# A change to a kernel

A Trainium2 kernel in raw Bass. Each change is traced through the code before it is run; then its result is given, and at the end why.

## The inputs

The reference program's inputs, by name, type and shape:

~~~text
r_dense_t: float32 [512, 256]
ids: int32 [512, 26]
tbl_0: float32 [1000, 64]
tbl_1: float32 [125000, 64]
tbl_2: float32 [1000, 64]
tbl_3: float32 [12500, 64]
tbl_4: float32 [12500, 64]
tbl_5: float32 [12500, 64]
tbl_6: float32 [1000, 64]
tbl_7: float32 [12500, 64]
tbl_8: float32 [1000, 64]
tbl_9: float32 [1250, 64]
tbl_10: float32 [125000, 64]
tbl_11: float32 [1250, 64]
tbl_12: float32 [1250, 64]
tbl_13: float32 [1000, 64]
tbl_14: float32 [1000, 64]
tbl_15: float32 [1250, 64]
tbl_16: float32 [1000, 64]
tbl_17: float32 [1250, 64]
tbl_18: float32 [125000, 64]
tbl_19: float32 [1000, 64]
tbl_20: float32 [1250, 64]
tbl_21: float32 [1000, 64]
tbl_22: float32 [12500, 64]
tbl_23: float32 [1000, 64]
tbl_24: float32 [1000, 64]
tbl_25: float32 [1000, 64]
W_top1: float32 [768, 512]
b_top1: float32 [512]
W_top2: float32 [512, 256]
b_top2: float32 [256]
W_top3: float32 [256, 1]
L0_rec_Wd: float32 [128, 256]
L0_rec_gd: float32 [128]
L0_rec_bd: float32 [128]
L0_rec_Ws: float32 [128, 64]
L0_rec_gs: float32 [128]
L0_rec_bs: float32 [128]
L0_rec_Wsi: float32 [32, 26]
L0_rec_gsi: float32 [32]
L0_rec_bsi: float32 [32]
L0_rec_Wl: float32 [512, 528]
L0_rec_gl: float32 [512]
L0_rec_bl: float32 [512]
~~~

## The kernel

This version passes the check below. Parts that the changes do not touch are left out, as marked.

~~~python
from contextlib import ExitStack
import numpy as np
import concourse.bass as bass
from concourse import mybir
ALU = mybir.AluOpType
ACT = mybir.ActivationFunctionType
AX = mybir.AxisListType
F32 = mybir.dt.float32
I32 = mybir.dt.int32
P = 128
VOCAB = [1000, 125000, 1000, 12500, 12500, 12500, 1000, 12500, 1000, 1250, 125000, 1250, 1250, 1000,
         1000, 1250, 1000, 1250, 125000, 1000, 1250, 1000, 12500, 1000, 1000, 1000]
NF = len(VOCAB)
D = 64
EW = 128
PR = 32
B = 512
CHUNKS = B // P
HALF = P // 2
TILES = HALF * NF // P
QUARTERS = 4
QB = HALF // QUARTERS
SLOTS = CHUNKS * QUARTERS
SPAN = 6
MAXD = 512
USED = 384
DENSE = 256
H1 = 512
H2 = 256
BANDS = 4
BAND = PR // BANDS
MOMENTS = PR + 2
KU = USED // P
KD = DENSE // P
EPS = 1e-5
def pair_pieces():
    pieces, at = [], 0
# ... lines 38 to 45 left out
PIECES = pair_pieces()
KZ = PIECES[-1][0] + 1
MOVES = 16 * (len(PIECES) + 1)
LAST_BY_SP = [piece for piece in PIECES if piece[0] % 2 == 0]
LAST_BY_ACT = [piece for piece in PIECES if piece[0] % 2 == 1]
def first_sample(t):
    return P * t // NF
def tiles_of(q):
    end = [-(-(q1 + 1) * QB * NF // P) for q1 in range(QUARTERS)]
    begin = end[q - 1] if q else 0
    return begin, end[q] - begin
def mix_parts(q):
    parts = []
    for t in range(TILES):
        lo = max(q * QB, first_sample(t))
        hi = min((q + 1) * QB, (P * (t + 1) - 1) // NF + 1)
        if lo < hi:
            parts.append((t, lo - first_sample(t), lo - q * QB, hi - lo))
    return parts
PACK = {}
# ... lines 66 to 69 left out
PACKED = max(end for _, end in PACK.values())
PAIR_PACK = {}
# ... lines 72 to 75 left out
PAIR_COLUMNS = max(end for _, end in PAIR_PACK.values())
def tower(nc, table, ids, offs, small, row_w, owner, dense_t, wd_t, pairs, wl, w1, w2, z_dram, s_dram, out):
    with ExitStack() as ctx:
        def sb(name, shape, dt=F32):
            return ctx.enter_context(nc.sbuf_tensor(name, shape, dt))
        def psum(name, shape):
            return ctx.enter_context(nc.psum_tensor(name, shape, F32))
        def sem(name):
            return ctx.enter_context(nc.semaphore(name))
        turn_ps = psum("turn_ps", [P, 512])
        quad_ps = psum("quad_ps", [P, 512])
        mix_ps = psum("mix_ps", [P, 512])
        dots_ps = psum("dots_ps", [P, 512])
        proj_ps = psum("proj_ps", [P, 2, 512])
        o_ps = psum("o_ps", [P, 512])
        o_turn_ps = psum("o_turn_ps", [P, 512])
        dense_ps = [o_ps[:], o_turn_ps[:], o_ps[:], o_turn_ps[:]]
        x_ps = dots_ps
        xsum_ps = dots_ps
        moment_ps = o_ps[0:MOMENTS, :]
        h1_ps = [quad_ps[:], mix_ps[:], turn_ps[:], proj_ps[:, 0, :]]
        h2_ps = [dots_ps[:], proj_ps[:, 1, :]]
        h2_last_ps = o_turn_ps
        y_ps = o_ps[:, 0:CHUNKS]
        ids_sb = sb("ids_sb", [P, CHUNKS * TILES * 2], I32)
        offs_sb = sb("offs_sb", [P, CHUNKS * TILES * 2], I32)
        rows_sb = sb("rows_sb", [P, CHUNKS * TILES * 2], I32)
        e_rows = sb("e_rows", [P, CHUNKS, TILES, 2 * D])
        e_unit = sb("e_unit", [P, TILES, 2 * D])
        e_cols = sb("e_cols", [P, 2, 4 * P])
        e_prod = sb("e_prod", [P, 4 * 2, D])
        var_n = sb("var_n", [P, 8])
        std_n = sb("std_n", [P, 8])
# ... lines 109 to 122 left out
        eye_sb, ws_sb, wsi_sb, gs_sb, gd_sb, bd_sb, gl_sb, bl_sb, b1_sb, b2_sb, w3_sb = (
            small_sb[:, begin:end] for begin, end in PACK.values())
# ... lines 125 to 159 left out
        w1_sb = sb("w1_sb", [P, KU + KD, H1])
        w2_sb = sb("w2_sb", [P, H1 // P, H2])
        o_sq = sb("o_sq", [P, MAXD])
        o_var = sb("o_var", [P, 1])
        o_std = sb("o_std", [P, 1])
        o_rstd = sb("o_rstd", [P, 1])
        o_unit = sb("o_unit", [P, USED])
        o_sb = sb("o_sb", [P, KU, B])
        h1_dense = sb("h1_dense", [P, H1 // P, B])
        h1_sb = sb("h1_sb", [P, H1 // P, B])
        h2_sb = sb("h2_sb", [P, H2 // P, B])
        y_out = sb("y_out", [P, CHUNKS])
        ids_in, small_in, mixw_in, dense_in = sem("ids_in"), sem("small_in"), sem("mixw_in"), sem("dense_in")
        w1_in, wl_in, w2_in, out_done = sem("w1_in"), sem("wl_in"), sem("w2_in"), sem("out_done")
        pairs_in, w1_dense_in = sem("pairs_in"), sem("w1_dense_in")
        gathered = [[sem(f"gathered{chunk}_{q}") for q in range(QUARTERS)] for chunk in range(CHUNKS)]
        rows_ready = sem("rows_ready")
        consts = sem("consts")
        prep_dve, prep_pe, prep_act = sem("prep_dve"), sem("prep_pe"), sem("prep_act")
        turned, cols_ready, quad_done, var_ready, std_ready, unit_ready = (
            sem(n) for n in ("turned", "cols_ready", "quad_done", "var_ready", "std_ready", "unit_ready"))
        mixed, f_ready, projected, sq_ready, ssq_ready, stdp_ready = (
            sem(n) for n in ("mixed", "f_ready", "projected", "sq_ready", "ssq_ready", "stdp_ready"))
        y_ready, x_placed, dotted, z_saved, z_moved = (
# ... lines 184 to 188 left out
        xsum_done, xsum_saved, pick_ready, moment_done, moment_saved, moment_ready = (
            sem(n) for n in ("xsum_done", "xsum_saved", "pick_ready", "moment_done", "moment_saved", "moment_ready"))
        o_done, osq_done, ostd_done, orstd_done, o_scaled, o_turned, o_saved, x_ready, moments_ready = (
            sem(n) for n in ("o_done", "osq_done", "ostd_done", "orstd_done", "o_scaled", "o_turned",
                             "o_saved", "x_ready", "moments_ready"))
        wl_summed, z_out = sem("wl_summed"), sem("z_out")
        dense_done, dense_saved, wl_mean_ready, wl_ready, h1_summed, o_saved_dve = (
            sem(n) for n in ("dense_done", "dense_saved", "wl_mean_ready", "wl_ready", "h1_summed", "o_saved_dve"))
        h1_done, h1_ready, h2_done, h2_ready, top_done, y_done = (
            sem(n) for n in ("h1_done", "h1_ready", "h2_done", "h2_ready", "top_done", "y_done"))
        block = ctx.enter_context(nc.Block())
        def place(s):
            return s // QUARTERS, s % QUARTERS
        def wait(eng, semaphore, count):
            if not isinstance(count, int) or count > 0:
                eng.wait_ge(semaphore, count)
        def is_last(chunk):
            return isinstance(chunk, int) and chunk == CHUNKS - 1
        def o_turned_to(chunk, j):
            if is_last(chunk) and j == KU - 1:
                return h1_ps[H1 // P - 1][:, 0:P]
            return o_turn_ps[:, P * j:P * (j + 1)]
        def read_piece(eng, chunk, pairs_on_rows, piece, semaphore):
            t, row, band, pair, number = piece
            eng.dma_start(pairs_on_rows[row:row + number, t, :, :],
                          z_dram[chunk, band, :, :].rearrange("(k p) (c g) -> (p c) k g", k=4, g=PR)[pair:pair + number, :, :]
                          ).then_inc(semaphore, 16)
        def read_moments(eng, chunk, semaphore):
            eng.dma_start(moments[0:PR, chunk, :, :], s_dram[chunk, :, :].rearrange("(k p) g -> p k g", k=4)
                          ).then_inc(semaphore, 16)
        @block.sync
        def _(sp):
            sp.dma_start(ids_sb[:], ids).then_inc(ids_in, 16)
            sp.dma_start(offs_sb[:], offs).then_inc(ids_in, 16)
            sp.dma_start(small_sb[:], small).then_inc(small_in, 16)
            sp.dma_start(wd_sb[:], wd_t).then_inc(dense_in, 16)
            sp.dma_start(dense_sb[:], dense_t).then_inc(dense_in, 16)
            sp.dma_start(w1_sb[:, KU:KU + KD, :], w1[:, KU:KU + KD, :]).then_inc(w1_dense_in, 16)
            sp.dma_start(row_w_sb[:], row_w).then_inc(mixw_in, 16)
            sp.dma_start(owner_sb[:], owner).then_inc(mixw_in, 16)
            sp.dma_start(pairs_sb[:], pairs).then_inc(pairs_in, 16)
            for q in range(3):
                sp.wait_ge(gathered[0][q], 32 * tiles_of(q)[1])
                begin, end = q * KZ // 3, (q + 1) * KZ // 3
                sp.dma_start(wl_sb[:, begin:end, :], wl[:, begin:end, :]).then_inc(wl_in, 16)
            sp.wait_ge(gathered[0][3], 32 * tiles_of(3)[1])
            sp.dma_start(w1_sb[:, 0:KU, :], w1[:, 0:KU, :]).then_inc(w1_in, 16)
            sp.dma_start(w2_sb[:], w2).then_inc(w2_in, 16)
            def write_z(chunk):
                sp.wait_ge(z_saved, chunk * QUARTERS + QUARTERS)
                mine = z_mine[:, bass.ds(chunk, 1), :, :]
                sp.dma_start(z_dram[bass.ds(chunk, 1), :, :, :].rearrange("s b p n -> p (s b) n"),
                             mine[:, :, 1:PR + 1, :].rearrange("p s (b c) g -> p (s b) (c g)", b=BANDS)).then_inc(z_out, 16)
                sp.dma_start(s_dram[bass.ds(chunk, 1), :, :].rearrange("s p g -> p (s g)"),
                             mine[:, :, 0, :].rearrange("p s g -> p (s g)")).then_inc(z_out, 16)
                sp.wait_ge(z_out, chunk * 32 + 32)
            def read_z(chunk):
                for piece in PIECES:
                    read_piece(sp, chunk, z_pairs, piece, z_moved)
                read_moments(sp, chunk, z_moved)
            write_z(0)
            read_z(0)
            for chunk in range(1, CHUNKS - 1):
                write_z(chunk)
                sp.wait_ge(o_done, chunk)
                sp.wait_ge(moments_ready, chunk)
                read_z(chunk)
            last = CHUNKS - 1
            sp.wait_ge(z_saved, SLOTS)
            sp.dma_start(z_dram[last, :, :, :].rearrange("b p n -> p b n"),
                         z_mine[:, last, 1:PR + 1, :].rearrange("p (b c) g -> p b (c g)", b=BANDS)).then_inc(z_last_out, 16)
            sp.wait_ge(z_last_out, 16)
            for piece in LAST_BY_SP:
                read_piece(sp, last, z_last, piece, z_last_in[piece[0]])
            sp.wait_ge(s_last_out, 16)
            read_moments(sp, last, s_last_in)
            sp.wait_ge(y_done, 1)
            sp.dma_start(out, y_out[:]).then_inc(out_done, 16)
            sp.wait_ge(out_done, 16)
        @block.gpsimd
        def _(pool):
            pool.memset(ones[:], 1.0).then_inc(consts, 1)
            pool.memset(eps[:], EPS).then_inc(consts, 1)
            pool.memset(gram[:], 0.0).then_inc(consts, 1)
            pool.memset(proj_w[:], 0.0).then_inc(consts, 1)
            pool.memset(feats[:, :, :, 0], 1.0).then_inc(consts, 1)
            pool.wait_ge(rows_ready, 1)
            def after_round(i):
                if i >= 1:
                    pool.wait_ge(dotted, i)
                elif i == 0:
                    pool.wait_ge(mixed, 1)
            for chunk in range(CHUNKS):
                for q in range(QUARTERS):
                    after_round(chunk * QUARTERS + q - 2)
                    t0, nt = tiles_of(q)
                    for t in range(t0, t0 + nt):
                        for ab in range(2):
                            col = (chunk * TILES + t) * 2 + ab
                            pool.indirect_dma_start(
                                out=e_rows[:, chunk, t, D * ab:D * (ab + 1)], out_offset=None, in_=table,
                                in_offset=bass.IndirectOffsetOnAxis(ap=rows_sb[:, col:col + 1], axis=0),
                            ).then_inc(gathered[chunk][q], 16)
        @block.tensor
        def _(pe):
# ... lines 294 to 296 left out
            pe.matmul(quad_ps[:, 0:PR], ones[0:NF, :], wsi_c[:], start=True, stop=True).then_inc(prep_pe, 1)
            pe.transpose(turn_ps[:, 0:D], ws_c[:], eye_sb[0:D, 0:D]).then_inc(prep_pe, 1)
            pe.wait_ge(prep_act, 2)
            pe.matmul(mix_ps[:, 0:D], ws_rows[:].rearrange("p a d -> p (a d)"), ws_rows[:, 0, :], start=True,
                      stop=True).then_inc(prep_pe, 1)
            pe.wait_ge(prep_act, 3)
            pe.transpose(o_turn_ps[0:D, 0:EW], ws_grows[:], eye_sb).then_inc(prep_pe, 1)
            pe.wait_ge(dense_in, 32)
            pe.wait_ge(prep_dve, 3)
            for j in range(KD):
                mm = pe.matmul(x_ps[:], wd_c[:, j, :], dense_sb[:, j, :], start=(j == 0), stop=(j == KD - 1))
            mm.then_inc(prep_pe, 1)
            def top_dense(j):
                if j >= 2:
                    pe.wait_ge(dense_saved, j - 1)
                for c in range(KD):
                    mm = pe.matmul(dense_ps[j], w1_sb[:, KU + c, P * j:P * (j + 1)], dense_sb[:, c, :],
                                   start=(c == 0), stop=(c == KD - 1))
                mm.then_inc(dense_done, 1)
            pe.wait_ge(w1_dense_in, 16)
            top_dense(0)
            pe.wait_ge(prep_act, 6)
            pe.matmul(proj_ps[:, 1, :], ones[:], x_sq[:], start=True, stop=True).then_inc(prep_pe, 1)
            def sum_x():
                pe.wait_ge(x_ready, 1)
                pe.matmul(xsum_ps[:], ones[:], x_sb[:], start=True, stop=True).then_inc(xsum_done, 1)
            def weigh_moments(first, number):
                pe.wait_ge(wl_in, 16 * 3)
                pe.wait_ge(pick_ready, 1)
                pe.wait_ge(dense_saved, H1 // P)
                for c in range(first, first + number):
                    mm = pe.matmul(moment_ps, pick[:, c, :], wl_sb[:, c, :], start=(c == 0), stop=(c == KZ - 1))
                if first + number == KZ:
                    mm.then_inc(moment_done, 1)
            def turn(s):
                chunk, q = place(s)
                t0, nt = tiles_of(q)
                pe.wait_ge(gathered[chunk][q], 32 * nt)
                wait(pe, cols_ready, s)
                for t in range(nt):
                    mm = pe.transpose(turn_ps[:, P * t:P * (t + 1)], e_rows[:, chunk, t0 + t, :], eye_sb)
                mm.then_inc(turned, 1)
            def mix(s):
                _, q = place(s)
                pe.wait_ge(unit_ready, s + 1)
                wait(pe, f_ready, 2 * s)
                for n, (t, lo, at, number) in enumerate(mix_parts(q)):
                    mm = pe.matmul(mix_ps[:, PR * at:PR * (at + number)], e_unit[:, t, :],
                                   mixw_sb[:, t, lo:lo + number, :].rearrange("k b p -> k (b p)"),
                                   start=(n == 0), stop=(n == len(mix_parts(q)) - 1), skip_group_check=True)
                mm.then_inc(mixed, 1)
            def quad(s):
                _, q = place(s)
                _, nt = tiles_of(q)
                pe.wait_ge(cols_ready, s + 1)
                wait(pe, var_ready, s)
                for t in range(nt):
                    mm = pe.matmul(quad_ps[:, P * t:P * (t + 1)], e_cols[:, q % 2, P * t:P * (t + 1)], gram[:],
                                   start=True, stop=True)
                mm.then_inc(quad_done, 1)
            def dots(s):
                _, q = place(s)
                if s == 0:
                    pe.wait_ge(xsum_saved, 1)
                pe.wait_ge(y_ready, 2 * s + 2)
                pe.wait_ge(x_placed, s + 1)
                wait(pe, z_saved, s)
                for g in range(2 * QB // 4):
                    for k in range(4):
                        f = feats[:, q % 2, 4 * g + k, :]
                        mm = pe.matmul(dots_ps[PR * k:PR * (k + 1), (PR + 1) * g:(PR + 1) * (g + 1)], f[:, 2:PR + 2],
                                       f[:, 0:PR + 1], start=True, stop=True)
                mm.then_inc(dotted, 1)
            def project(s, ab):
                _, q = place(s)
                wait(pe, y_ready, 2 * s - 1 + ab)
                pe.wait_ge(f_ready, 2 * s + ab + 1)
                pe.matmul(proj_ps[:, ab, :], proj_w[:], f_sb[:, q % 2, ab, :], start=True,
                          stop=True).then_inc(projected, 1)
            def linear(chunk, part=range(KZ + 1)):
                pe.wait_ge(wl_ready, KZ)
                pe.wait_ge(moment_ready, 1)
                wait(pe, o_scaled, chunk)
                if not is_last(chunk):
                    pe.wait_ge(z_moved, chunk * MOVES + MOVES)
                pairs_on_rows, moments_on_rows = (z_last, moment_last) if is_last(chunk) else (z_pairs, moment_cols)
                for c in part:
                    if is_last(chunk) and c < KZ:
                        pe.wait_ge(z_last_in[c], 16 * sum(piece[0] == c for piece in PIECES))
                    if c < KZ:
                        pe.matmul(o_ps[:], pairs_on_rows[:, c, :, :].rearrange("p k g -> p (k g)"), wl_sb[:, c, :],
                                  start=(c == 0), stop=False)
                    else:
                        pe.wait_ge(moments_ready, chunk + 1)
                        pe.matmul(o_ps[:], moments_on_rows[:], moment_w[:], start=False, stop=True).then_inc(o_done, 1)
            def turn_o(chunk):
                pe.wait_ge(o_scaled, chunk + 1)
                wait(pe, o_saved, chunk)
                if is_last(chunk):
                    pe.wait_ge(h1_summed, H1 // P)
                for j in range(KU):
                    mm = pe.transpose(o_turned_to(chunk, j), o_unit[:, P * j:P * (j + 1)], eye_sb)
                mm.then_inc(o_turned, 1)
            def top_1(j, first, number):
                for c in range(KU):
                    mm = pe.matmul(h1_ps[j][:, P * first:P * (first + number)], w1_sb[:, c, P * j:P * (j + 1)],
                                   o_sb[:, c, P * first:P * (first + number)], start=(c == 0), stop=(c == KU - 1))
                return mm
            for i in range(SLOTS - 1):
                turn(i)
                if i >= 1:
                    project(i - 1, 0)
                quad(i)
                if i >= 1:
                    project(i - 1, 1)
                mix(i)
                if i == 1:
                    sum_x()
                if i < 3:
                    top_dense(i + 1)
                if i == 3:
                    weigh_moments(0, 3)
                if i == 4:
                    weigh_moments(3, KZ - 3)
                if i in (6, 10):
                    linear(i // 4 - 1, range(0, 3))
                if i in (7, 11):
                    linear(i // 4 - 1, range(3, KZ + 1))
                if i in (9, 13):
                    turn_o(i // 4 - 2)
                if i == SLOTS - 2:
                    linear(CHUNKS - 2, range(0, 4))
                    project(i, 0)
                    project(i, 1)
                if i >= 1:
                    dots(i - 1)
            last = SLOTS - 1
            turn(last)
            quad(last)
            linear(CHUNKS - 2, range(4, KZ + 1))
            mix(last)
            dots(last - 1)
            project(last, 0)
            project(last, 1)
            pe.wait_ge(w1_in, 16)
            pe.wait_ge(o_saved, CHUNKS - 2)
            pe.wait_ge(var_ready, SLOTS)
            pe.wait_ge(cols_ready, SLOTS)
            top_1(0, 0, CHUNKS - 2)
            turn_o(CHUNKS - 2)
            top_1(1, 0, CHUNKS - 2)
            top_1(2, 0, CHUNKS - 2)
            dots(last)
            pe.wait_ge(o_saved, CHUNKS - 1)
            for j in range(3):
                top_1(j, CHUNKS - 2, 1).then_inc(h1_done, 1)
            top_1(3, 0, CHUNKS - 1).then_inc(h1_done, 1)
            def top_2(first, number, turn, part=range(H1 // P)):
                for c in part:
                    pe.wait_ge(h1_ready, H1 // P * turn + c + 1)
                    for j in range(H2 // P):
                        to = (h2_last_ps[:, P * j:P * (j + 1)] if turn else h2_ps[j][:, P * first:P * (first + number)])
                        mm = pe.matmul(to, w2_sb[:, c, P * j:P * (j + 1)],
                                       h1_sb[:, c, P * first:P * (first + number)],
                                       start=(c == 0 and not (turn and j)),
                                       stop=(c == H1 // P - 1), skip_group_check=True)
                        if c == H1 // P - 1:
                            mm.then_inc(h2_done, 1)
            def top_3(first, number, turn):
                pe.wait_ge(h2_ready, H2 // P * (turn + 1))
                for chunk in range(first, first + number):
                    for c in range(H2 // P):
                        mm = pe.matmul(y_ps[:, chunk:chunk + 1], h2_sb[:, c, P * chunk:P * (chunk + 1)], w3_sb[:, c:c + 1],
                                       start=(c == 0), stop=(c == H2 // P - 1))
                return mm
            pe.wait_ge(w2_in, 16)
            pe.wait_ge(z_saved, SLOTS)
            top_2(0, CHUNKS - 1, 0, range(0, 2))
            linear(CHUNKS - 1)
            top_2(0, CHUNKS - 1, 0, range(2, 3))
            turn_o(CHUNKS - 1)
            top_2(0, CHUNKS - 1, 0, range(3, 4))
            pe.wait_ge(o_saved, CHUNKS)
            pe.wait_ge(o_saved_dve, 1)
            for j in range(H1 // P):
                top_1(j, CHUNKS - 1, 1).then_inc(h1_done, 1)
            top_2(CHUNKS - 1, 1, 1)
            top_3(0, CHUNKS - 1, 0)
            top_3(CHUNKS - 1, 1, 1).then_inc(top_done, 1)
        @block.scalar
        def _(act):
            act.wait_ge(consts, 5)
            act.activation(x_std[:, 0:1], eps[:, 0:1], ACT.Sqrt)
            act.wait_ge(small_in, 16)
            act.wait_ge(prep_pe, 1)
            for half in range(2):
                for ab in range(2):
                    last = act.copy(f_sb[D:P, half, ab, :].rearrange("p (b q) -> p b q", q=PR),
                                    quad_ps[D:P, 0:PR].unsqueeze(1).to_broadcast([P - D, QB, PR]))
            last.then_inc(prep_act, 1)
            act.wait_ge(prep_pe, 2)
            act.copy(ws_rows[:], turn_ps[:, 0:D].unsqueeze(1).to_broadcast([P, 2, D])).then_inc(prep_act, 1)
            act.activation(ws_grows[:], turn_ps[:, 0:D], ACT.Copy, scale=gs_sb[:, 0:1]).then_inc(prep_act, 1)
            act.wait_ge(prep_pe, 3)
            act.copy(gram[0:D, 0:D], mix_ps[0:D, 0:D])
            act.copy(gram[D:P, D:P], mix_ps[D:P, 0:D]).then_inc(prep_act, 1)
            act.wait_ge(prep_pe, 4)
            act.copy(proj_w[D:D + 1, :], ws_sb[D:D + 1, :])
            act.copy(proj_w[0:D, :], o_turn_ps[0:D, 0:EW]).then_inc(prep_act, 1)
            act.wait_ge(prep_pe, 5)
            act.activation(x_sq[:], x_ps[:], ACT.Square).then_inc(prep_act, 1)
            act.wait_ge(prep_pe, 6)
            act.activation(x_std[:], proj_ps[:, 1, :], ACT.Sqrt, bias=eps[:, 0:1], scale=1.0 / EW).then_inc(prep_act, 1)
            def save_dense(j):
                act.wait_ge(dense_done, j + 1)
                act.copy(h1_dense[:, j, :], dense_ps[j]).then_inc(dense_saved, 1)
            save_dense(0)
            def square(s, ab):
                wait(act, ssq_ready, 2 * (s - 1) + ab + 1)
                act.wait_ge(projected, 2 * s + ab + 1)
                act.activation(y_sq[:, QB * ab:QB * (ab + 1), :].rearrange("p b q -> p (b q)"),
                               proj_ps[:, ab, :], ACT.Square).then_inc(sq_ready, 1)
            def save_cols(s):
                _, q = place(s)
                _, nt = tiles_of(q)
                act.wait_ge(turned, s + 1)
                wait(act, quad_done, s - 1)
                act.copy(e_cols[:, q % 2, 0:P * nt], turn_ps[:, 0:P * nt]).then_inc(cols_ready, 1)
            def save_f(s):
                _, q = place(s)
                act.wait_ge(mixed, s + 1)
                wait(act, projected, 2 * s - 2)
                for ab in range(2):
                    act.copy(f_sb[0:D, q % 2, ab, :], mix_ps[D * ab:D * (ab + 1), :]).then_inc(f_ready, 1)
            def root_n(s):
                act.wait_ge(var_ready, s + 1)
                act.activation(std_n[:], var_n[:], ACT.Sqrt, bias=eps[:, 0:1], scale=1.0 / EW).then_inc(std_ready, 1)
            def root_p(s):
                act.wait_ge(ssq_ready, 2 * s + 2)
                act.activation(std_p[:], var_p[:], ACT.Sqrt, bias=eps[:, 0:1], scale=1.0 / PR).then_inc(stdp_ready, 1)
# ... lines 537 to 545 left out
            def save_z(s):
                chunk, q = place(s)
                act.wait_ge(dotted, s + 1)
                n = 2 * QB // 4
                act.copy(z_mine[:, bass.ds(chunk, 1), :, n * q:n * (q + 1)].rearrange("p s c g -> p (s c) g"),
                         dots_ps[:, 0:(PR + 1) * n].rearrange("p (g c) -> p c g", c=PR + 1)).then_inc(z_saved, 1)
            def save_xsum():
                act.wait_ge(xsum_done, 1)
                act.copy(moments[PR:PR + 1, :, :, :].rearrange("p s k g -> p (s k g)"),
                         xsum_ps[PR:PR + 1, :]).then_inc(xsum_saved, 1)
            def save_moment_w():
                act.wait_ge(moment_done, 1)
                act.activation(moment_w[:], moment_ps, ACT.Copy, scale=gsi_m[0:MOMENTS, :]).then_inc(moment_saved, 1)
            def gain_wl(first, number):
                act.wait_ge(wl_mean_ready, 1)
                act.wait_ge(moment_done, 1)
                for c in range(first, first + number):
                    act.activation(wl_sb[:, c, :], wl_sb[:, c, :], ACT.Identity, bias=wl_bias[:, c:c + 1],
                                   scale=wl_gain[:, c:c + 1]).then_inc(wl_ready, 1)
            def take_moments(chunk):
                if is_last(chunk):
                    act.wait_ge(s_last_in, 16)
                else:
                    act.wait_ge(z_moved, chunk * MOVES + MOVES)
                    wait(act, o_done, chunk)
                act.copy((moment_last if is_last(chunk) else moment_cols)[:],
                         moments[:, chunk, :, :].rearrange("p k g -> p (k g)")).then_inc(moments_ready, 1)
            def square_o(chunk):
                act.wait_ge(o_done, chunk + 1)
                act.activation(o_sq[:], o_ps[:], ACT.Square, accum_out=o_var[:]).then_inc(osq_done, 1)
            def root_o(chunk):
                act.wait_ge(osq_done, chunk + 1)
                act.activation(o_std[:], o_var[:], ACT.Sqrt, bias=eps[:, 0:1], scale=1.0 / MAXD).then_inc(ostd_done, 1)
            def scale_o(chunk):
                act.wait_ge(orstd_done, chunk + 1)
                act.activation(o_unit[:], o_ps[:, 0:USED], ACT.Copy, scale=o_rstd[:, 0:1]).then_inc(o_scaled, 1)
            def save_o(chunk):
                act.wait_ge(o_turned, chunk + 1)
                for j in range(KU - 1 if is_last(chunk) else KU):
                    last_copy = act.activation(o_sb[:, j, P * chunk:P * (chunk + 1)], o_turned_to(chunk, j),
                                               ACT.Identity, bias=bl_sb[:, j:j + 1], scale=gl_sb[:, j:j + 1])
                last_copy.then_inc(o_saved, 1)
            def end_round(i):
                square(i, 1)
                place_x(i)
                root_p(i)
            for i in range(SLOTS - 1):
# ... lines 593 to 600 left out
                    save_xsum()
                if i < 3:
                    save_dense(i + 1)
                if i == 4:
                    save_moment_w()
                if i == 5:
                    gain_wl(0, KZ)
                if i in (6, 10, 14):
                    take_moments((i - 6) // 4)
                if i in (8, 12):
                    square_o(i // 4 - 2)
                    root_o(i // 4 - 2)
                    scale_o(i // 4 - 2)
                if i in (9, 13):
                    save_o(i // 4 - 2)
                if i == SLOTS - 2:
                    square(i, 0)
                    end_round(i)
                if i >= 1:
                    save_z(i - 1)
            last = SLOTS - 1
            save_cols(last)
            root_n(last)
# ... lines 624 to 627 left out
            save_z(last - 1)
            square(last, 0)
            square(last, 1)
            root_p(last)
            save_o(CHUNKS - 2)
            save_z(last)
            act.wait_ge(z_saved, SLOTS)
            act.dma_start(s_dram[CHUNKS - 1, :, :], z_mine[:, CHUNKS - 1, 0, :]).then_inc(s_last_out, 16)
            def relu_1(j, first, number, turn):
                act.wait_ge(h1_summed, H1 // P * turn + j + 1)
                at = slice(P * first, P * (first + number))
                act.activation(h1_sb[:, j, at], h1_dense[:, j, at], ACT.Relu,
                               bias=b1_sb[:, j:j + 1]).then_inc(h1_ready, 1)
            def relu_2(j, first, number, turn):
                act.wait_ge(h2_done, H2 // P * 2 if turn else j + 1)
                at = slice(P * first, P * (first + number))
                act.activation(h2_sb[:, j, at], h2_last_ps[:, P * j:P * (j + 1)] if turn else h2_ps[j][:, at], ACT.Relu,
                               bias=b2_sb[:, j:j + 1]).then_inc(h2_ready, 1)
            for j in range(3):
                relu_1(j, 0, CHUNKS - 1, 0)
            act.wait_ge(z_last_out, 16)
            for piece in LAST_BY_ACT:
                read_piece(act, CHUNKS - 1, z_last, piece, z_last_in[piece[0]])
            relu_1(3, 0, CHUNKS - 1, 0)
            take_moments(CHUNKS - 1)
            square_o(CHUNKS - 1)
            root_o(CHUNKS - 1)
            scale_o(CHUNKS - 1)
            save_o(CHUNKS - 1)
            relu_2(0, 0, CHUNKS - 1, 0)
            for j in range(H1 // P):
                relu_1(j, CHUNKS - 1, 1, 1)
            for j in range(H2 // P):
                relu_2(j, CHUNKS - 1, 1, 1)
            act.wait_ge(top_done, 1)
            act.copy(y_out[:], y_ps).then_inc(y_done, 1)
        @block.vector
        def _(dve):
            links = [0]
            def link(instruction):
                links[0] += 1
                instruction.then_inc(chain, 1)
                dve.wait_ge(chain, links[0])
            def centre(out, in_, mean, width):
                link(dve.tensor_reduce(mean, in_, AX.X, ALU.add))
                link(dve.tensor_scalar(mean, mean, 1.0 / width, None, ALU.mult))
                return dve.tensor_tensor(out, in_, mean.unsqueeze(2).to_broadcast(list(in_.shape)), ALU.subtract)
            dve.wait_ge(ids_in, 32)
            dve.tensor_tensor(rows_sb[:], ids_sb[:], offs_sb[:], ALU.add).then_inc(rows_ready, 1)
            dve.wait_ge(small_in, 16)
            centre(ws_c[:].unsqueeze(1), ws_sb[0:D, :].unsqueeze(1), ws_mean[:], EW).then_inc(prep_dve, 1)
# ... lines 679 to 690 left out
            def norm_x():
                dve.wait_ge(prep_act, 7)
                link(dve.reciprocal(x_rstd[:], x_std[:]))
                link(dve.tensor_tensor(x_unit[:], x_ps[:], x_rstd[:], ALU.mult))
                dve.tensor_scalar(x_sb[:], x_unit[:], gd_sb[:, 0:1], bd_sb[:, 0:1], ALU.mult,
                                  ALU.add).then_inc(x_ready, 1)
            def variance_p(s, ab):
                wait(dve, stdp_ready, s)
                dve.wait_ge(sq_ready, 2 * s + ab + 1)
                dve.tensor_reduce(var_p[:, QB * ab:QB * (ab + 1)], y_sq[:, QB * ab:QB * (ab + 1), :], AX.X,
                                  ALU.add).then_inc(ssq_ready, 1)
            def variance_n(s):
                chunk, q = place(s)
                t0, nt = tiles_of(q)
                dve.wait_ge(quad_done, s + 1)
                wait(dve, std_ready, s)
                dve.wait_ge(gathered[chunk][q], 32 * nt)
                dve.tensor_tensor(e_prod[:, 0:2 * nt, :].rearrange("p a d -> p (a d)"), quad_ps[:, 0:P * nt],
                                  e_rows[:, chunk, t0:t0 + nt, :].rearrange("p t d -> p (t d)"), ALU.mult).then_inc(prod_done, 1)
                dve.wait_ge(prod_done, s + 1)
                dve.tensor_reduce(var_n[:, 0:2 * nt], e_prod[:, 0:2 * nt, :], AX.X, ALU.add).then_inc(var_ready, 1)
            def invert_p(s):
                dve.wait_ge(stdp_ready, s + 1)
                dve.reciprocal(rstd_p[:], std_p[:]).then_inc(rstdp_done, 1)
            def norm_p(s):
                _, q = place(s)
                wide = [P, QB, PR]
                dve.wait_ge(rstdp_done, s + 1)
                wait(dve, dotted, s - 1)
                for ab in range(2):
                    dve.tensor_tensor(feats[:, q % 2, QB * ab:QB * (ab + 1), 2:PR + 2],
                                      proj_ps[:, ab, :].rearrange("p (b q) -> p b q", q=PR),
                                      rstd_p[:, QB * ab:QB * (ab + 1)].unsqueeze(2).to_broadcast(wide),
                                      ALU.mult).then_inc(y_ready, 1)
            def norm_n(s):
# ... lines 726 to 731 left out
                dve.tensor_tensor(e_unit[:, t0:t0 + nt, :].rearrange("p t (a d) -> p (t a) d", d=D),
                                  e_rows[:, chunk, t0:t0 + nt, :].rearrange("p t (a d) -> p (t a) d", d=D),
                                  rstd_n[:, 0:2 * nt].unsqueeze(2).to_broadcast([P, 2 * nt, D]),
                                  ALU.mult).then_inc(unit_ready, 1)
            def mean_wl(first, number):
                dve.wait_ge(wl_in, 16 * 3)
                dve.tensor_reduce(wl_mean[:, first:first + number], wl_sb[:, first:first + number, :], AX.X,
                                  ALU.add).then_inc(wl_summed, 1)
                if first + number == KZ:
                    dve.wait_ge(wl_summed, 2)
                    link(dve.tensor_scalar(wl_mean[:], wl_mean[:], -1.0 / MAXD, None, ALU.mult))
                    dve.tensor_tensor(wl_bias[:], wl_mean[:], wl_gain[:], ALU.mult).then_inc(wl_mean_ready, 1)
            def choose_moments():
                dve.wait_ge(pairs_in, 16)
                shape = [P, KZ, MOMENTS]
                link(dve.tensor_tensor(pick_p[:], is_p.rearrange("p (k m) -> p k m", m=MOMENTS),
                                       bsi_c.unsqueeze(2).to_broadcast(shape), ALU.mult))
                link(dve.tensor_tensor(pick_c[:], is_c.rearrange("p (k m) -> p k m", m=MOMENTS),
                                       bsi_p.unsqueeze(2).to_broadcast(shape), ALU.mult))
                link(dve.tensor_tensor(pick[:], pick_p[:], pick_c[:], ALU.add))
                link(dve.tensor_tensor(one_w[:], bsi_p, bsi_c, ALU.mult))
                dve.tensor_scalar(pick[:, :, MOMENTS - 1], one_w[:], float(EW), None, ALU.mult).then_inc(pick_ready, 1)
                link(dve.tensor_tensor(wl_gain[:], gsi_p, gsi_c, ALU.mult))
            def centre_moment_w():
                dve.wait_ge(moment_saved, 1)
                link(dve.tensor_reduce(moment_mean[:], moment_w[:], AX.X, ALU.add))
                link(dve.tensor_scalar(moment_mean[:], moment_mean[:], 1.0 / MAXD, None, ALU.mult))
                dve.tensor_scalar(moment_w[:], moment_w[:], moment_mean[:, 0:1], None,
                                  ALU.subtract).then_inc(moment_ready, 1)
            def invert_o(chunk):
                dve.wait_ge(ostd_done, chunk + 1)
                dve.reciprocal(o_rstd[:], o_std[:]).then_inc(orstd_done, 1)
            def save_o(chunk):
                j = KU - 1
                dve.wait_ge(o_turned, chunk + 1)
                dve.tensor_scalar(o_sb[:, j, P * chunk:P * (chunk + 1)], o_turned_to(chunk, j),
                                  gl_sb[:, j:j + 1], bl_sb[:, j:j + 1], ALU.mult, ALU.add).then_inc(o_saved_dve, 1)
            def scale_o(chunk):
                dve.wait_ge(orstd_done, chunk + 1)
                dve.tensor_scalar(o_unit[:], o_ps[:, 0:USED], o_rstd[:, 0:1], None, ALU.mult).then_inc(o_scaled, 1)
            def relu_2(j, first, number):
                dve.wait_ge(h2_done, j + 1)
                at = slice(P * first, P * (first + number))
                dve.tensor_scalar(h2_sb[:, j, at], h2_ps[j][:, at], b2_sb[:, j:j + 1], 0.0, ALU.add,
                                  ALU.max).then_inc(h2_ready, 1)
            for i in range(SLOTS):
                variance_n(i)
                if 1 <= i < SLOTS - 1:
                    variance_p(i - 1, 0)
                norm_n(i)
                if 1 <= i < SLOTS - 1:
                    variance_p(i - 1, 1)
                    invert_p(i - 1)
                    norm_p(i - 1)
                if i == SLOTS - 2:
                    variance_p(i, 0)
                    variance_p(i, 1)
                    invert_p(i)
                    norm_p(i)
                if i == 0:
                    norm_x()
                if i in (8, 12):
                    invert_o(i // 4 - 2)
                if i == 1:
                    choose_moments()
                if i == 3:
                    mean_wl(0, 3)
                if i == 4:
                    mean_wl(3, KZ - 3)
                if i == 5:
                    centre_moment_w()
            last = SLOTS - 1
            invert_o(CHUNKS - 2)
            scale_o(CHUNKS - 2)
            variance_p(last, 0)
            variance_p(last, 1)
            invert_p(last)
            norm_p(last)
            def add_dense(first, number, turn):
                for j in range(H1 // P):
                    dve.wait_ge(h1_done, H1 // P * turn + j + 1)
                    at = slice(P * first, P * (first + number))
                    dve.tensor_tensor(h1_dense[:, j, at], h1_ps[j][:, at], h1_dense[:, j, at],
                                      ALU.add).then_inc(h1_summed, 1)
            add_dense(0, CHUNKS - 1, 0)
            invert_o(CHUNKS - 1)
            save_o(CHUNKS - 1)
            relu_2(1, 0, CHUNKS - 1)
            add_dense(CHUNKS - 1, 1, 1)
def kernel(**inputs):
    import concourse.bacc as bacc
    from concourse.bass_utils import run_bass_kernel_spmd
    a = {k: np.asarray(v) for k, v in inputs.items()}
    def by_partition(m):
        return np.ascontiguousarray(m.reshape(-1, P, m.shape[1]).transpose(1, 0, 2))
    def columns(v):
        return np.ascontiguousarray(v.reshape(-1, P).T)
    order = np.arange(B).reshape(CHUNKS, 2, QUARTERS, QB // 4, 4).transpose(0, 4, 2, 1, 3).reshape(-1)
    small = np.zeros((P, PACKED), np.float32)
    def put(name, v):
        begin, end = PACK[name]
        small[:v.shape[0], begin:end] = v
# ... lines 834 to 850 left out
    first = np.array([first_sample(t) for t in range(TILES)])[:, None]
    owner = ((sample - first)[:, :, None] == np.arange(SPAN)).astype(np.float32).transpose(1, 0, 2)
    p_of, c_of = np.zeros((P, KZ), int), np.zeros((P, KZ), int)
    for t, row, band, pair, number in PIECES:
# ... lines 855 to 880 left out
        "wl": wl,
        "w1": by_partition(np.concatenate([w1[:USED], w1[MAXD:]])),
        "w2": by_partition(a["W_top2"]),
    }
    nc = bacc.Bacc("TRN2", target_bir_lowering=False, num_devices=1)
    args = [nc.dram_tensor(f"{name}_dram", v.shape, mybir.dt.from_np(v.dtype), kind="ExternalInput").ap()
            for name, v in arrays.items()]
    args.append(nc.dram_tensor("z_dram", (CHUNKS, BANDS, P, BAND * PR), F32).ap())
    args.append(nc.dram_tensor("s_dram", (CHUNKS, P, PR), F32).ap())
    args.append(nc.dram_tensor("out_dram", (P, CHUNKS), F32, kind="ExternalOutput").ap())
    tower(nc, *args)
    r = run_bass_kernel_spmd(nc, [{f"{name}_dram": v for name, v in arrays.items()}], core_ids=[0])
    y = np.empty((B, 1), np.float32)
    y[order, 0] = r.results[0]["out_dram"].T.reshape(-1)
    return y
~~~

## The check

Each version is built for the chip and then run in the instruction-level simulator with its race detector on. The run must end, and the outputs must be finite and agree with the reference within bounds. A version can fail by a data race, a semaphore race, a deadlock, NaN or inf, wrong values, a read of memory that it has not written, or a refusal by the build. The simulator fills memory that was never written with NaN and refuses most reads of bytes that still belong to an earlier tile.

## Change 1, to the kernel above

~~~diff
--- before.py
+++ after.py
@@ -96,7 +96,9 @@
         h1_ps = [quad_ps[:], mix_ps[:], turn_ps[:], proj_ps[:, 0, :]]
         h2_ps = [dots_ps[:], proj_ps[:, 1, :]]
         h2_last_ps = o_turn_ps
-        y_ps = o_ps[:, 0:CHUNKS]
+        h1_early_ps = o_turn_ps
+        y_ps = dots_ps[0:1, P * (CHUNKS - 1):P * CHUNKS]
+        y_early_ps = turn_ps[0:1, :]
         ids_sb = sb("ids_sb", [P, CHUNKS * TILES * 2], I32)
         offs_sb = sb("offs_sb", [P, CHUNKS * TILES * 2], I32)
         rows_sb = sb("rows_sb", [P, CHUNKS * TILES * 2], I32)
@@ -168,7 +170,7 @@
         h1_dense = sb("h1_dense", [P, H1 // P, B])
         h1_sb = sb("h1_sb", [P, H1 // P, B])
         h2_sb = sb("h2_sb", [P, H2 // P, B])
-        y_out = sb("y_out", [P, CHUNKS])
+        y_out = sb("y_out", [1, B])
         ids_in, small_in, mixw_in, dense_in = sem("ids_in"), sem("small_in"), sem("mixw_in"), sem("dense_in")
         w1_in, wl_in, w2_in, out_done = sem("w1_in"), sem("wl_in"), sem("w2_in"), sem("out_done")
         pairs_in, w1_dense_in = sem("pairs_in"), sem("w1_dense_in")
@@ -196,6 +198,8 @@
             sem(n) for n in ("dense_done", "dense_saved", "wl_mean_ready", "wl_ready", "h1_summed", "o_saved_dve"))
         h1_done, h1_ready, h2_done, h2_ready, top_done, y_done = (
             sem(n) for n in ("h1_done", "h1_ready", "h2_done", "h2_ready", "top_done", "y_done"))
+        early_done, early_added, top_early_done, y_early_done = (
+            sem(n) for n in ("early_done", "early_added", "top_early_done", "y_early_done"))
         block = ctx.enter_context(nc.Block())
         def place(s):
             return s // QUARTERS, s % QUARTERS
@@ -262,6 +266,7 @@
                 read_piece(sp, last, z_last, piece, z_last_in[piece[0]])
             sp.wait_ge(s_last_out, 16)
             read_moments(sp, last, s_last_in)
+            sp.wait_ge(y_early_done, 1)
             sp.wait_ge(y_done, 1)
             sp.dma_start(out, y_out[:]).then_inc(out_done, 16)
             sp.wait_ge(out_done, 16)
@@ -392,6 +397,10 @@
             def turn_o(chunk):
                 pe.wait_ge(o_scaled, chunk + 1)
                 wait(pe, o_saved, chunk)
+                if chunk == 1:
+                    pe.wait_ge(early_added, 2)
+                if chunk == 2:
+                    pe.wait_ge(early_added, 3)
                 if is_last(chunk):
                     pe.wait_ge(h1_summed, H1 // P)
                 for j in range(KU):
@@ -402,6 +411,13 @@
                     mm = pe.matmul(h1_ps[j][:, P * first:P * (first + number)], w1_sb[:, c, P * j:P * (j + 1)],
                                    o_sb[:, c, P * first:P * (first + number)], start=(c == 0), stop=(c == KU - 1))
                 return mm
+            def top_early(chunk, j):
+                pe.wait_ge(w1_in, 16)
+                pe.wait_ge(o_saved, chunk + 1)
+                for c in range(KU):
+                    mm = pe.matmul(h1_early_ps[:, P * j:P * (j + 1)], w1_sb[:, c, P * j:P * (j + 1)],
+                                   o_sb[:, c, P * chunk:P * (chunk + 1)], start=(c == 0), stop=(c == KU - 1))
+                return mm
             for i in range(SLOTS - 1):
                 turn(i)
                 if i >= 1:
@@ -409,6 +425,15 @@
                 quad(i)
                 if i >= 1:
                     project(i - 1, 1)
+                if i in (6, 10, 14):
+                    linear(i // 4 - 1, range(0, 2))
+                if i in (7, 11):
+                    linear(i // 4 - 1, range(3, 5))
+                if i in (8, 12):
+                    turn_o(i // 4 - 2)
+                if i in (9, 13):
+                    top_early(i // 4 - 2, 0)
+                    top_early(i // 4 - 2, 1)
                 mix(i)
                 if i == 1:
                     sum_x()
@@ -418,39 +443,39 @@
                     weigh_moments(0, 3)
                 if i == 4:
                     weigh_moments(3, KZ - 3)
-                if i in (6, 10):
-                    linear(i // 4 - 1, range(0, 3))
+                if i in (6, 10, 14):
+                    linear(i // 4 - 1, range(2, 3))
                 if i in (7, 11):
-                    linear(i // 4 - 1, range(3, KZ + 1))
+                    linear(i // 4 - 1, range(5, KZ + 1))
                 if i in (9, 13):
-                    turn_o(i // 4 - 2)
+                    top_early(i // 4 - 2, 2).then_inc(early_done, 1)
+                if i == 10:
+                    top_early(0, 3).then_inc(early_done, 1)
                 if i == SLOTS - 2:
-                    linear(CHUNKS - 2, range(0, 4))
                     project(i, 0)
                     project(i, 1)
                 if i >= 1:
                     dots(i - 1)
             last = SLOTS - 1
             turn(last)
+            linear(CHUNKS - 2, range(3, 4))
             quad(last)
             linear(CHUNKS - 2, range(4, KZ + 1))
+            dots(last - 1)
             mix(last)
-            dots(last - 1)
             project(last, 0)
             project(last, 1)
             pe.wait_ge(w1_in, 16)
-            pe.wait_ge(o_saved, CHUNKS - 2)
             pe.wait_ge(var_ready, SLOTS)
             pe.wait_ge(cols_ready, SLOTS)
-            top_1(0, 0, CHUNKS - 2)
             turn_o(CHUNKS - 2)
-            top_1(1, 0, CHUNKS - 2)
-            top_1(2, 0, CHUNKS - 2)
+            pe.wait_ge(o_saved, CHUNKS - 1)
+            pe.wait_ge(f_ready, 2 * SLOTS)
+            for j in range(2):
+                top_1(j, CHUNKS - 2, 1).then_inc(h1_done, 1)
             dots(last)
-            pe.wait_ge(o_saved, CHUNKS - 1)
-            for j in range(3):
-                top_1(j, CHUNKS - 2, 1).then_inc(h1_done, 1)
-            top_1(3, 0, CHUNKS - 1).then_inc(h1_done, 1)
+            top_1(2, CHUNKS - 2, 1).then_inc(h1_done, 1)
+            top_1(3, 1, CHUNKS - 2).then_inc(h1_done, 1)
             def top_2(first, number, turn, part=range(H1 // P)):
                 for c in part:
                     pe.wait_ge(h1_ready, H1 // P * turn + c + 1)
@@ -464,24 +489,23 @@
                             mm.then_inc(h2_done, 1)
             def top_3(first, number, turn):
                 pe.wait_ge(h2_ready, H2 // P * (turn + 1))
-                for chunk in range(first, first + number):
-                    for c in range(H2 // P):
-                        mm = pe.matmul(y_ps[:, chunk:chunk + 1], h2_sb[:, c, P * chunk:P * (chunk + 1)], w3_sb[:, c:c + 1],
-                                       start=(c == 0), stop=(c == H2 // P - 1))
+                for c in range(H2 // P):
+                    mm = pe.matmul(y_ps if turn else y_early_ps[:, P * first:P * (first + number)], w3_sb[:, c:c + 1],
+                                   h2_sb[:, c, P * first:P * (first + number)], start=(c == 0), stop=(c == H2 // P - 1))
                 return mm
             pe.wait_ge(w2_in, 16)
             pe.wait_ge(z_saved, SLOTS)
-            top_2(0, CHUNKS - 1, 0, range(0, 2))
+            top_2(0, CHUNKS - 1, 0)
             linear(CHUNKS - 1)
-            top_2(0, CHUNKS - 1, 0, range(2, 3))
+            top_3(0, CHUNKS - 1, 0).then_inc(top_early_done, 1)
             turn_o(CHUNKS - 1)
-            top_2(0, CHUNKS - 1, 0, range(3, 4))
             pe.wait_ge(o_saved, CHUNKS)
             pe.wait_ge(o_saved_dve, 1)
             for j in range(H1 // P):
+                if j == 2:
+                    pe.wait_ge(y_early_done, 1)
                 top_1(j, CHUNKS - 1, 1).then_inc(h1_done, 1)
             top_2(CHUNKS - 1, 1, 1)
-            top_3(0, CHUNKS - 1, 0)
             top_3(CHUNKS - 1, 1, 1).then_inc(top_done, 1)
         @block.scalar
         def _(act):
@@ -607,11 +631,11 @@
                     gain_wl(0, KZ)
                 if i in (6, 10, 14):
                     take_moments((i - 6) // 4)
+                if i in (7, 11):
+                    square_o(i // 4 - 1)
+                    root_o(i // 4 - 1)
+                    scale_o(i // 4 - 1)
                 if i in (8, 12):
-                    square_o(i // 4 - 2)
-                    root_o(i // 4 - 2)
-                    scale_o(i // 4 - 2)
-                if i in (9, 13):
                     save_o(i // 4 - 2)
                 if i == SLOTS - 2:
                     square(i, 0)
@@ -634,6 +658,7 @@
             act.wait_ge(z_saved, SLOTS)
             act.dma_start(s_dram[CHUNKS - 1, :, :], z_mine[:, CHUNKS - 1, 0, :]).then_inc(s_last_out, 16)
             def relu_1(j, first, number, turn):
+                act.wait_ge(early_added, 3)
                 act.wait_ge(h1_summed, H1 // P * turn + j + 1)
                 at = slice(P * first, P * (first + number))
                 act.activation(h1_sb[:, j, at], h1_dense[:, j, at], ACT.Relu,
@@ -649,18 +674,18 @@
             for piece in LAST_BY_ACT:
                 read_piece(act, CHUNKS - 1, z_last, piece, z_last_in[piece[0]])
             relu_1(3, 0, CHUNKS - 1, 0)
+            relu_2(0, 0, CHUNKS - 1, 0)
             take_moments(CHUNKS - 1)
             square_o(CHUNKS - 1)
             root_o(CHUNKS - 1)
             scale_o(CHUNKS - 1)
             save_o(CHUNKS - 1)
-            relu_2(0, 0, CHUNKS - 1, 0)
             for j in range(H1 // P):
                 relu_1(j, CHUNKS - 1, 1, 1)
             for j in range(H2 // P):
                 relu_2(j, CHUNKS - 1, 1, 1)
             act.wait_ge(top_done, 1)
-            act.copy(y_out[:], y_ps).then_inc(y_done, 1)
+            act.copy(y_out[:, P * (CHUNKS - 1):B], y_ps).then_inc(y_done, 1)
         @block.vector
         def _(dve):
             links = [0]
@@ -774,6 +799,14 @@
                 at = slice(P * first, P * (first + number))
                 dve.tensor_scalar(h2_sb[:, j, at], h2_ps[j][:, at], b2_sb[:, j:j + 1], 0.0, ALU.add,
                                   ALU.max).then_inc(h2_ready, 1)
+            early = [0]
+            def add_early(chunk, j, number):
+                early[0] += 1
+                dve.wait_ge(early_done, early[0])
+                at = slice(P * chunk, P * (chunk + 1))
+                dve.tensor_tensor(h1_dense[:, j:j + number, at],
+                                  h1_early_ps[:, P * j:P * (j + number)].rearrange("p (j b) -> p j b", b=P),
+                                  h1_dense[:, j:j + number, at], ALU.add).then_inc(early_added, 1)
             for i in range(SLOTS):
                 variance_n(i)
                 if 1 <= i < SLOTS - 1:
@@ -790,8 +823,12 @@
                     norm_p(i)
                 if i == 0:
                     norm_x()
-                if i in (8, 12):
-                    invert_o(i // 4 - 2)
+                if i in (7, 11):
+                    invert_o(i // 4 - 1)
+                if i in (9, 13):
+                    add_early(i // 4 - 2, 0, 3)
+                if i == 10:
+                    add_early(0, 3, 1)
                 if i == 1:
                     choose_moments()
                 if i == 3:
@@ -810,13 +847,15 @@
             def add_dense(first, number, turn):
                 for j in range(H1 // P):
                     dve.wait_ge(h1_done, H1 // P * turn + j + 1)
-                    at = slice(P * first, P * (first + number))
+                    at = slice(P * (first if turn or j < 3 else 1), P * (first + number))
                     dve.tensor_tensor(h1_dense[:, j, at], h1_ps[j][:, at], h1_dense[:, j, at],
                                       ALU.add).then_inc(h1_summed, 1)
-            add_dense(0, CHUNKS - 1, 0)
+            add_dense(CHUNKS - 2, 1, 0)
+            relu_2(1, 0, CHUNKS - 1)
             invert_o(CHUNKS - 1)
             save_o(CHUNKS - 1)
-            relu_2(1, 0, CHUNKS - 1)
+            dve.wait_ge(top_early_done, 1)
+            dve.tensor_copy(y_out[:, 0:P * (CHUNKS - 1)], y_early_ps[:, 0:P * (CHUNKS - 1)]).then_inc(y_early_done, 1)
             add_dense(CHUNKS - 1, 1, 1)
 def kernel(**inputs):
     import concourse.bacc as bacc
@@ -887,9 +926,9 @@
             for name, v in arrays.items()]
     args.append(nc.dram_tensor("z_dram", (CHUNKS, BANDS, P, BAND * PR), F32).ap())
     args.append(nc.dram_tensor("s_dram", (CHUNKS, P, PR), F32).ap())
-    args.append(nc.dram_tensor("out_dram", (P, CHUNKS), F32, kind="ExternalOutput").ap())
+    args.append(nc.dram_tensor("out_dram", (1, B), F32, kind="ExternalOutput").ap())
     tower(nc, *args)
     r = run_bass_kernel_spmd(nc, [{f"{name}_dram": v for name, v in arrays.items()}], core_ids=[0])
     y = np.empty((B, 1), np.float32)
-    y[order, 0] = r.results[0]["out_dram"].T.reshape(-1)
+    y[order, 0] = r.results[0]["out_dram"].reshape(-1)
     return y
~~~

### Trace

1. The diff in order.
- `h1_early_ps` aliases `o_turn_ps`; `y_ps` becomes `dots_ps[0:1, 384:512]`; `y_early_ps` is `turn_ps[0:1, :]`; `y_out` becomes `[1, 512]`.
- Four semaphores are added: `early_done`, `early_added`, `top_early_done`, `y_early_done`. SP waits on the last before the output DMA.
- TensorE: `turn_o` gains `early_added` waits; `top_early` is new; `linear` is re-split; `turn_o` moves to rounds 8 and 12; `dots(14)` moves before `mix(15)`; the late `top_1` calls shrink; `top_3` is transposed and split.
- ScalarE: `square_o/root_o/scale_o` move to rounds 7 and 11, `save_o` to 8 and 12; `relu_1` waits `early_added` 3; `relu_2(0)` moves up.
- VectorE: `add_early` is new, `invert_o` moves to 7 and 11, `add_dense` is narrowed, `relu_2(1)` moves up, and a copy into `y_out` is added.
- Host: the output is `(1, B)`, without `.T`.

2. Coverage of `linear`. Chunks 0 and 1 run 0–1, 2, 3–4, then `range(5, KZ + 1)`. Chunk 2 runs 0–1 and 2 in round 14, then 3, then 4..KZ. `KZ` comes from `pair_pieces`, partly left out; for any KZ of 4 or more every index occurs once, and the thirds and `KZ - 3` already assume KZ above 3. The open group sits in `o_ps`; nothing else writes that bank meanwhile, since `top_early` and `turn_o` use `o_turn_ps`.

3. Can the earlier `linear` hang? Round 6 waits `wl_ready` KZ (ScalarE round 5), `moment_ready` 1 (VectorE round 5) and `z_moved` MOVES (after `z_saved` 4, ScalarE round 4). None needs PE past round 5. Round 10 needs `o_scaled` 1 from ScalarE round 7, and `z_saved` 8 from round 8. Round 14 needs `o_scaled` 2 from round 11, `z_saved` 12 from round 12, and `o_done` 2 and `moments_ready` 2, from rounds 11 and 10. All lie earlier.

4. Can ScalarE round 7 hang? `square_o(0)` waits `o_done` 1, issued by PE after `mix(7)`; that piece needs `moments_ready` 1 from ScalarE round 6. `scale_o(0)` needs `invert_o(0)`, which follows `norm_p(6)` on VectorE. The ScalarE lines between the loop header and `save_xsum()` are left out, so their order is not settled by print. `dots(6)` and `save_z(6)` come later and nothing printed in `invert_o` waits for them. PE round 8 then runs `turn_o(0)` with `o_scaled` 1, and ScalarE `save_o(0)` in round 8 finds `o_turned` 1. No printed cycle.

5. Does `top_early` collide in the `o_turn_ps` bank? In round 9 `pe.wait_ge(o_saved, chunk + 1)` is 1, so ScalarE has finished reading the transposes. Three groups fill columns 0–383 and the third raises `early_done` to 1. VectorE round 9 then reads 0–383. The Trainium skill's PSUM page makes any two engines on one bank and quadrant collide, even at disjoint columns. PE's next write there is `top_early(0, 3)` in round 10, columns 384–511, with no `early_added` wait of its own.
 It follows `mix(10)`, whose `pe.wait_ge(unit_ready, s + 1)` is 11. That increment is on the multiply at the end of `norm_n(10)`, VectorE round 10, queued after round 9's `add_early`. The skill states VectorE is strict FIFO; moreover `variance_n(10)` between them waits on `prod_done` of its own multiply. The read is therefore behind `unit_ready` 11, and the bank is free.

6. The counts of that handshake. `early_done` reaches 1 (round 9), 2 (round 10), 3 (round 13). `early[0]` takes 1, 2, 3 in the same rounds. `turn_o(1)` in round 12 waits `early_added` 2; `turn_o(2)` waits 3. In round 13 the third piece of chunk 1 has no reader between it and the first two, because VectorE waits `early_done` 3. `w1_in` comes from SP, issued after `gathered[0][3]` and before any `write_z`, so round 9 can proceed.

7. Is each slice of `h1_dense` summed exactly once? Early: chunk 0, j 0–2; chunk 0, j 3; chunk 1, j 0–2. Late: j 0–2 on 256:384, and j 3 on 128:384, matching `top_1(3, 1, CHUNKS - 2)`. Chunk 3 uses 384:512. Nothing is missed or doubled, and the VectorE updates do not overlap. The dense seed is written by `save_dense`; PE passed `dense_saved` 4 in round 3, before `early_done`. `relu_1` waits both `early_added` 3 and `h1_summed`.

8. Late `top_1` banks. `var_ready` 16 frees `quad_ps`, `cols_ready` 16 frees `turn_ps`, and the new `f_ready` 32 frees `mix_ps`. `proj_ps[:, 0]` is written by `top_1(3, ...)` after `dots(15)`, whose `y_ready` 32 is past `norm_p(15)`; ScalarE's squares precede that through `sq_ready`. `o_saved` 3 covers chunks 1 and 2 of `o_sb`. `dots(14)` before `mix(15)` needs `y_ready` 30 and `z_saved` 14, both from round 14; `x_placed` 15 follows `end_round(14)`, though `place_x` is partly left out.

9. `o_unit` and statistics. `scale_o(1)` on ScalarE follows `save_o(0)`, which saw `o_turned` 1. VectorE's `scale_o(2)` follows `orstd_done` 3, a count its own reciprocal supplies after `ostd_done` 3; the lines for `square_o(2)` are left out and unaltered.

10. Tail progress. PE runs all of `top_2` for three chunks before `linear(3)`. It needs `h1_ready` 4; ScalarE's `relu_1(3)` follows `z_last_out`, which SP issues at `z_saved` 16. `relu_2(0)` waits `h2_done` 1 and `relu_2(1)` waits 2, both supplied by that `top_2`. ScalarE then does `take_moments(3)`, releasing the final `linear` piece. `top_3` early waits `h2_ready` 2; both relus precede anything depending on `linear(3)`. No cycle.

11. `y_early_ps` in `turn_ps`. Its last reader was `add_dense` j 2, queued before `relu_2(1)` on VectorE, whose increment is needed for `h2_ready` 2. The product is `w3_sb[:, c]` stationary `[128, 1]` and `h2_sb` moving `[128, 384]`, output `[1, 384]` within one bank. VectorE copies after `top_early_done`; PE's write of columns 384–511 at j 2 waits `y_early_done` 1. VectorE reaches that copy after `save_o(3)`, whose `turn_o(3)` PE issues before the wait. Closed.

12. `y_ps` in `dots_ps`. `relu_2(0)` read columns 0–383; the last `top_3` waits `h2_ready` 4, which orders it. ScalarE writes `y_out` 384–511 after `top_done`, VectorE 0–383; SP waits both done semaphores. The host flattening gives chunk-major order, as the transposed form did.

13. `o_turn_ps` for `top_2(3, 1, 1)`: `o_saved` 4 precedes it, and `start` occurs only for c 0, j 0, so j 1 overwrites cleared bits. `turn_o(3)` into `proj_ps[:, 0, 0:128]` waits `h1_summed` 4.

14. Weighing. No fault is found. The riskiest access is `top_early(0, 3)` beside `add_early(0, 0, 3)` in one bank, closed by `pe.wait_ge(unit_ready, s + 1)` in `mix(10)`. The residual risk is in lines left out. The forecast is a pass.

Verdict before the run: it passes the check (chance of passing: 85 in 100).

### Result

The version passed the check. It also gave the right result on a Trainium2 chip.

## Why change 1 passed

A near version failed with a data race:

~~~text
PsumBankConflict: PSUM bank conflict (core 0): PE WRITE(proj_ps) and the earlier DVE READ(proj_ps) both use PSUM bank 4, partitions 0-31, and nothing orders them: the earlier instruction is DVE instruction #194 and engine PE is only synchronized with DVE instructions through #193.
Prior Instruction I-2549 : DVE TensorCopy wait:S[top_early_done]>=1 out=[dt.float32@y_out_set:[[512, 1], [1, 384]]] in=[dt.float32@proj_ps_set:[[1024, 1], [1, 384]]]  update:S[y_done]++1
[cut]
~~~

From that version to this one:

~~~diff
--- before.py
+++ after.py
@@ -99,5 +99,5 @@
         h1_early_ps = o_turn_ps
         y_ps = dots_ps[0:1, P * (CHUNKS - 1):P * CHUNKS]
-        y_early_ps = proj_ps[0:1, 0, :]
+        y_early_ps = turn_ps[0:1, :]
         ids_sb = sb("ids_sb", [P, CHUNKS * TILES * 2], I32)
         offs_sb = sb("offs_sb", [P, CHUNKS * TILES * 2], I32)
@@ -199,5 +199,6 @@
         h1_done, h1_ready, h2_done, h2_ready, top_done, y_done = (
             sem(n) for n in ("h1_done", "h1_ready", "h2_done", "h2_ready", "top_done", "y_done"))
-        early_done, early_added, top_early_done = (sem(n) for n in ("early_done", "early_added", "top_early_done"))
+        early_done, early_added, top_early_done, y_early_done = (
+            sem(n) for n in ("early_done", "early_added", "top_early_done", "y_early_done"))
         block = ctx.enter_context(nc.Block())
         def place(s):
@@ -266,5 +267,6 @@
             sp.wait_ge(s_last_out, 16)
             read_moments(sp, last, s_last_in)
-            sp.wait_ge(y_done, 2)
+            sp.wait_ge(y_early_done, 1)
+            sp.wait_ge(y_done, 1)
             sp.dma_start(out, y_out[:]).then_inc(out_done, 16)
             sp.wait_ge(out_done, 16)
@@ -501,4 +503,6 @@
             pe.wait_ge(o_saved_dve, 1)
             for j in range(H1 // P):
+                if j == 2:
+                    pe.wait_ge(y_early_done, 1)
                 top_1(j, CHUNKS - 1, 1).then_inc(h1_done, 1)
             top_2(CHUNKS - 1, 1, 1)
@@ -852,5 +856,5 @@
             save_o(CHUNKS - 1)
             dve.wait_ge(top_early_done, 1)
-            dve.tensor_copy(y_out[:, 0:P * (CHUNKS - 1)], y_early_ps[:, 0:P * (CHUNKS - 1)]).then_inc(y_done, 1)
+            dve.tensor_copy(y_out[:, 0:P * (CHUNKS - 1)], y_early_ps[:, 0:P * (CHUNKS - 1)]).then_inc(y_early_done, 1)
             add_dense(CHUNKS - 1, 1, 1)
 def kernel(**inputs):
~~~

The place that could most easily break is the early copy of `y_early_ps` on VectorE, next to PE's later `top_1` writes. In the near version `y_early_ps` was `proj_ps[0:1, 0, :]`, the bank that `h1_ps[3]` also uses. The message reports a PE write and VectorE's copy `I-2549` in PSUM bank 4, partitions 0-31. PE was synchronized only through VectorE #193, likely `save_o(3)` through `o_saved_dve`, while the copy is #194. The PE write is likely `top_1(3, CHUNKS - 1, 1)` into columns 384–511. The message and the Trainium skill's PSUM page agree on the rule: bank and quadrant decide, so disjoint columns do not help.

Here the copy increments `y_early_done`, and PE runs `pe.wait_ge(y_early_done, 1)` at `j == 2`, before `top_1` writes `turn_ps`. The wait cannot hang: the copy needs `top_early_done` and `o_turned` 4, both raised by PE earlier.

Moving to `turn_ps` removes a second fault, read from the code. `turn_o(3)` writes `proj_ps[:, 0, 0:128]` after the early `top_3` and before the copy, so it would overwrite 128 early results. In the passing version nothing writes `turn_ps` between the early `top_3` and the copy.

The trace in hindsight. Step 11 decided it: it names the `y_early_done` wait before the `j` 2 write and shows that PE issues `turn_o(3)` first. The riskiest access named in step 14, `top_early(0, 3)`, was a different one from the near version's fault; its closing line in step 5 holds. The trace did not see what the bank choice avoids, the `turn_o(3)` overwrite. Steps 2, 4, 8 and 9 touched left-out lines (`KZ`, ScalarE's round order, `place_x`, the lines for `square_o(2)`); the pass settles them for the simulator, and the chip run reported a right result.

To carry over. When a result is placed in a reused PSUM bank, list every later PE write to that bank, at any columns. Check that each comes behind a wait that covers the reader's read, or is itself covered by the reader's wait, and that none overwrites the result between its write and its read.
